# A change to a kernel

A Trainium2 kernel in raw Bass. Each change is traced through the code before it is run; then its result is given, and at the end why.

## The inputs

From the reference program:

~~~python
kernel_name = 'mk_gnn_resnorm_d2_gnn_r8_599f3b'
~~~

The reference program's inputs, by name, type and shape:

~~~text
x: float32 [12500, 64]
src: int32 [200000]
dst: int32 [200000]
L0_gnn_W1: float32 [64, 256]
L0_gnn_att_src1: float32 [4, 64]
L0_gnn_att_dst1: float32 [4, 64]
L0_gnn_b1: float32 [64]
L0_gnn_lW1: float32 [64, 64]
L0_gnn_lb1: float32 [64]
L0_gnn_W2: float32 [64, 256]
L0_gnn_att_src2: float32 [4, 64]
L0_gnn_att_dst2: float32 [4, 64]
L0_gnn_b2: float32 [64]
L0_gnn_lW2: float32 [64, 64]
L0_gnn_lb2: float32 [64]
L1_gnn_W_lin: float32 [128, 128]
L1_gnn_b_lin: float32 [128]
L1_gnn_W_out: float32 [64, 128]
L1_gnn_b_out: float32 [64]
~~~

## The kernel

This version passes the check below. Parts that the changes do not touch are left out, as marked.

~~~python
import math
from contextlib import ExitStack
from dataclasses import dataclass
import concourse.bass as bass
from concourse import mybir
F32 = mybir.dt.float32
I32 = mybir.dt.int32
BF16 = mybir.dt.bfloat16
ALU = mybir.AluOpType
ACT = mybir.ActivationFunctionType
AX = mybir.AxisListType
P = 128
RING = 6
@dataclass(frozen=True)
class Unit:
# ... lines 16 to 28 left out
    def below(self, u):
        return isinstance(self.q, int) and self.u < u
    def at_least(self, u):
        return isinstance(self.q, int) and self.u >= u
def unit(u):
    return Unit(u // RING, u % RING)
def build(nc, x, src, dst, W1, att_src1, att_dst1, b1, lW1, lb1, W2, att_src2, att_dst2, b2, lW2, lb2,
          W_lin, b_lin, W_out, b_out, out):
    N, D = x.shape
    E = src.shape[0]
    H = att_src1.shape[0]
    assert D == 64 and H == 4
    G = 12
    UE = G * P
    NU = -(-E // UE)
    FULL = E // UE
    LAST = E - FULL * UE
    LASTC = -(-LAST // P)
    W, HALO = 112, 48
    LO = [0, 3, 10, 16, 23, 30, 37, 44, 52, 59, 66, 74]
    HI = [13, 22, 32, 41, 50, 59, 68, 77, 85, 94, 103, 112]
    SUBS = [h - l for l, h in zip(LO, HI)]
    SUB = max(SUBS)
    THIRD = G // 3
    WIDE = [max(SUBS[THIRD * t:THIRD * t + THIRD]) for t in range(3)]
    assert NU == 131 and FULL == 130 and LASTC == 3 and HI[-1] == W
    SPAN = P + 2 * HALO
    EP = NU * UE
    NB = -(-N // P)
    NX = NB * P
    NT = N + P
# ... lines 60 to 62 left out
    GW, OW = D + 1 + H, H + D
    HALF = 72
    QUAD = 32
    RUNS = P // QUAD
# ... lines 67 to 69 left out
    NEG = -1e30
    OUTSIDE, BEFORE = 20000, -5
# ... lines 72 to 74 left out
    XLOADED, XSTORED = [16, 16, 16, 48], [32, 32, 32, 96]
    XGROUPS = [(b, min(b + 6, XB)) for b in range(0, XB, 6)]
# ... lines 77 to 82 stand in the diff
        if p == 2 and each3 is not None:
            each, tail = each3, tail3
        return 16 * each * c.q + 16 * (before + (tail if c.at_least(NU - 1) else each))
    def first_landed(p, c):
        return landed(p, c, 1, 1, 2, 2)
    def rest_landed(p, c):
        return landed(p, c, G - 1, LASTC - 1, G - 2, LASTC - 2)
# ... lines 90 to 94 left out
    with ctx:
        mem, x_prep, first, prep, late, banks = [ExitStack() for _ in range(6)]
        def sb(name, shape, dt=F32):
            return mem.enter_context(nc.sbuf_tensor(name, shape, dt))
        def sb_prep(name, shape, dt=F32):
            return prep.enter_context(nc.sbuf_tensor(name, shape, dt))
        def sb_x(name, shape, dt=F32):
            return x_prep.enter_context(nc.sbuf_tensor(name, shape, dt))
        def sb_over_x(name, shape, dt=F32):
            return first.enter_context(nc.sbuf_tensor(name, shape, dt))
        def sb_late(name, shape, dt=F32):
            return late.enter_context(nc.sbuf_tensor(name, shape, dt))
        def ps(name, shape):
            return banks.enter_context(nc.psum_tensor(name, shape, F32))
        def sem(name):
            return ctx.enter_context(nc.semaphore(name))
        flag = ctx.enter_context(nc.sbuf_tensor("flag", [1, 1], I32))
        def scratch(name, shape, dt=F32):
            return nc.dram_tensor(name, shape, dt).ap()
        dst_pad = scratch("dst_pad", [P + EP + 64], I32)
# ... lines 115 to 118 left out
        tab = [scratch("tab1", [NT, 2 * HALF]), scratch("tab2", [NT, 2 * HALF]), scratch("tab3", [NT, 4 * D])]
        halves = [t.rearrange("n (k c) -> (n k) c", k=2) for t in tab]
        sums_at = [scratch(f"sums_at{p}", [NX, H + H * (D + 1) if p < 2 else 3 * D]) for p in range(3)]
        ident = sb("ident", [P, P])
        ones = sb("ones", [P, P])
# ... lines 124 to 126 left out
        row_no = sb("row_no", [P, 1])
# ... lines 128 to 143 left out
        idx_all = sb("idx_all", [P, NU, G], I32)
# ... lines 145 to 155 stand in the diff
        cut = [sb(f"cut{k}", [P, SPAN + 1], BF16) for k in range(2)]
# ... lines 157 to 167 left out
        inv = sb("inv", [W, H])
# ... lines 169 to 174 stand in the diff
        inv_std = sb("inv_std", [W, 2])
        mean = sb("mean", [D + 1, W])
        x_in_sb = sb_x("x_in_sb", [XP, XB * D])
        x_tab = sb_x("x_tab", [XP, 2 * XPART, 2 * HALF])
        x_bias = sb_x("x_bias", [XP, OW])
# ... lines 180 to 189 left out
        prob3 = [sb_over_x(f"prob3{k}", [P, G, 2 * D]) for k in range(2)]
# ... lines 191 to 223 left out
        zeros = sb_prep("zeros", [P, 4 * D])
        prep.close()
        hot = [sb_late(f"hot{k}", [P, G, SUB]) for k in range(2)]
# ... lines 227 to 232 stand in the diff
        hot3 = [sb_late(f"hot3{k}", [P, G, W]) for k in range(2)]
        outer = [sb_late(f"outer{k}", [P, 2, 4 * QUAD]) for k in range(3)]
# ... lines 235 to 240 stand in the diff
        g_dst = sb_late("g_dst", [P, 3])
        g_src = sb_late("g_src", [P, 1], I32)
        g_at = sb_late("g_at", [P, 1], I32)
        g_to = sb_late("g_to", [P, 1], I32)
# ... lines 245 to 271 left out
        psum = ps("psum", [P, 4096])
        bank_t, bank_e, bank_s = psum[:, 0:1024], psum[:, 1024:2560], psum[:, 2560:3072]
        bank_h, bank_c = psum[:, 3072:3584], psum[:, 3584:4096]
# ... lines 275 to 293 left out
        extra = bank_c[0:W, 0:3 * D]
# ... lines 295 to 301 left out
        x_kept = sem("x_kept")
# ... lines 303 to 309 stand in the diff
        bias1_in = sem("bias1_in")
# ... lines 311 to 315 left out
        idx_made = sem("idx_made")
        x_turned = sem("x_turned")
# ... lines 318 to 324 stand in the diff
        runs_made = sem("runs_made")
# ... lines 326 to 331 left out
        cut_out = sem("cut_out")
# ... lines 333 to 341 stand in the diff
        first_in = [sem(f"first_in{s}") for s in range(RING)]
        rows_in = [sem(f"rows_in{s}") for s in range(RING)]
        own_in = [sem(f"own_in{k}") for k in range(RING)]
# ... lines 345 to 363 left out
        sums_kept = sem("sums_kept")
# ... lines 365 to 376 left out
        row_made = sem("row_made")
# ... lines 378 to 380 left out
        row_kept_a = sem("row_kept_a")
        row_kept_v = sem("row_kept_v")
        row_stored = sem("row_stored")
# ... lines 384 to 428 left out
        go = sem("go")
# ... lines 430 to 432 left out
        rows_of = (rows_g, rows_g, rows_e)
# ... lines 434 to 443 left out
        def prob3_of(c):
# ... lines 445 to 450 stand in the diff
            return mixed_end if c.at_least(NU - 1) else mixed
        def row_t_of(c):
            return bank_t[0:D, 0:W] if c.at_least(NU - 3) else row_t
        def sums_kept_in(c):
            return sums_end if c.at_least(NU - 1) else sums[:, :, :]
        TAIL = NU - 4
        def units(eng, end=NU):
# ... lines 458 to 467 left out
        NCH = -(-E // P)
# ... lines 469 to 534 left out
        def general_vector(dve):
# ... lines 536 to 542 left out
            def chunk(p, c):
# ... lines 544 to 570 left out
                done = c * (ch // H) + (2 * NCH if p == 2 else NCH * p)
# ... lines 572 to 695 left out
        def general_tensor(pe):
            pe.wait_ge(g_cleared, 16 * 3 * GB)
            for p in range(3):
                ch, sw = CH[p], SW[p]
                with pe.Fori(0, NCH) as c:
# ... lines 701 to 705 left out
                    done = c * (ch // H) + (2 * NCH if p == 2 else NCH * p)
# ... lines 707 to 752 left out
        def _(sp):
# ... lines 754 to 774 left out
            sp.dma_start(x_in_sb[0:XREST, (XB - 1) * D:XB * D], x[XP * (XB - 1):N, :]).then_inc(x_moved[-1], 16)
            sp.wait_ge(cleared, 5)
            sp.dma_start(cut_row[0:HALO].rearrange("(p e) -> p e", p=1), pad_b[0:1, 0:HALO]).then_inc(cut_out, 16)
# ... lines 778 to 785 stand in the diff
            sp.dma_start(w_next[0:D, 2 * H:2 * H + D], lW2).then_inc(weights_in, 16)
            sp.dma_start(w_next[D:D + 1, 2 * H:2 * H + D], lb2.rearrange("(a c) -> a c", a=1)).then_inc(weights_in, 16)
            sp.dma_start(bias_b[D:D + 1, :], b2.rearrange("(a c) -> a c", a=1)).then_inc(weights_in, 16)
            tab_rows = tab[0][0:XP * (XB - 1), :].rearrange("(p b) c -> p b c", p=XP)
            def store_x(k):
                e0, e1 = XPARTS[k]
                done = len([g for g in XGROUPS if g[0] < e1])
# ... lines 793 to 822 left out
            sp.dma_start(tab[0][XP * (XB - 1):N, :], x_tab[0:XREST, XB - 1 - e0, :]).then_inc(x_moved[-1], 16)
            for l, Wl in enumerate((W1, W2)):
                sp.dma_start(w_heads[l][0:D, :, 0:D], Wl.rearrange("k (h c) -> k h c", h=H)).then_inc(weights_in, 16)
            sp.wait_ge(base_in, 5)
# ... lines 827 to 836 stand in the diff
                if p < 2:
                    r = chunks(c) * H
                    sp.dma_start(cut[k][0:r, :], cut_rep.rearrange("c h e -> (c h) e")[bass.ds(G * H * c.u, r), :])\
                        .then_inc(cut_in[k], 32)
                else:
                    run = cut_row[bass.ds(UE * c.u, 1)]
# ... lines 843 to 853 left out
            def store(p, c):
# ... lines 855 to 857 left out
                at = base_of(c) if p < 2 else sp.value_load(low_i[0:1, bass.ds(c.u, 1)])
                sp.wait_ge(row_kept_v, n + 1)
                if p < 2:
                    sp.wait_ge(row_kept_a, n + 1)
                sp.sem_inc(go, 1)
                if not (p == 0 and c.below(1)):
# ... lines 864 to 870 stand in the diff
                if p == 2:
# ... lines 872 to 874 left out
                for u in range(2):
                    if p == 0 and u == 0:
# ... lines 877 to 883 stand in the diff
                for u in range(RING):
                    fetch_own(p, unit(u))
                sp.wait_ge(most_ready, NU * p + 1)
                sp.sem_inc(go, 1)
                fetch_cuts(p, unit(2))
                for c in units(sp):
# ... lines 890 to 895 left out
                    if not c.at_least(NU - 3):
                        sp.wait_ge(most_ready, n + 2)
                        sp.sem_inc(go, 1)
                        if p == 0 and c.below(4) and c.at_least(3):
                            sp.wait_ge(cut_spread, 16 * (len(SPREADS) - 1))
                        fetch_cuts(p, c.plus(3))
                    if p == 0 and c.below(3):
                        for i in range(2 * c.u + 1, min(2 * c.u + 3, len(SPREADS) - 1)):
# ... lines 904 to 910 stand in the diff
                            fetch_own(p, c.plus(RING - 1))
# ... lines 912 to 918 stand in the diff
            with sp.If(sp.value_load(flag[0:1, 0:1], min_val=0, max_val=1) > 0):
                general[0](sp)
        @block.gpsimd
        def _(pool):
            nc.gpsimd.memset(ident[:, :], 0.0).then_inc(consts_ready, 1)
            nc.gpsimd.memset(ones[:, :], 1.0).then_inc(consts_ready, 1)
# ... lines 925 to 927 left out
            nc.gpsimd.affine_select(out=ident[:, :], in_=ident[:, :], compare_op=ALU.not_equal, fill=1.0,
                                    base=0, pattern=[[-1, P]], channel_multiplier=1)\
                .then_inc(consts_ready, 1)
# ... lines 931 to 940 stand in the diff
                        for k in range(len(XLOADED)):
                            pool.wait_ge(x_moved[k], XSTORED[k])
                            pool.sem_inc(go, 1)
                    if p == 2 and not c.below(RING):
                        pool.wait_ge(share_ready, 4 * (n - RING + 1))
                        pool.wait_ge(own3_ready, c.u - 3)
                    pool.sem_inc(go, 1)
                    for j in range(chunks(c)):
                        if p < 2 and j == G - 1 and not c.below(RING):
                            pool.wait_ge(sums_ready, n - RING + 2)
                            pool.sem_inc(go, 1)
                        nc.gpsimd.indirect_dma_start(rows_of[p][:, G * c.s + j, 0:D] if raw else rows_of[p][:, G * c.s + j, :],
                                                     None, x if raw else halves[p],
                                                     bass.IndirectOffsetOnAxis(ap=idx_now[:, c.s, j:j + 1], axis=0))\
                            .then_inc(first_in[c.s] if j < (2 if p == 2 else 1) else rows_in[c.s], 16)
# ... lines 956 to 962 stand in the diff
                n = 2 * NU + u
                pool.wait_ge(row_kept_v, n + 1)
                if k == 0:
                    pool.wait_ge(row_stored, 32 * n)
                nc.gpsimd.indirect_dma_start(out, bass.IndirectOffsetOnAxis(ap=end_at[0:W, k:k + 1], axis=0),
                                             row_out[u % 2][:, :], None, bounds_check=N - 1, oob_is_err=False)\
# ... lines 969 to 972 left out
        def _(dve):
# ... lines 974 to 1114 left out
            done = 1
# ... lines 1116 to 1149 left out
            nc.vector.tensor_scalar(base_step[:, :], base_step[:, :], W + 0.5, None, ALU.is_gt, ALU.add,
                                    accum_out=outside[0:1, 9:10]).then_inc(test_step, 1)
            nc.vector.tensor_scalar(outside[0:1, 10:11], base_row[:, FULL - 2:FULL - 1], N - W + 0.5, None, ALU.is_gt)\
                .then_inc(test_step, 1)
            dve.wait_ge(test_step, 23)
            nc.vector.tensor_scalar(chunk_lo[0:1, 0:LASTC], chunk_lo[0:1, 0:LASTC], 0.0, None, ALU.is_lt, ALU.add,
                                    accum_out=outside[0:1, 6:7]).then_inc(test_step, 1)
# ... lines 1157 to 1163 stand in the diff
            dve.wait_ge(weights_ready, 14)
            for k in range(len(XLOADED)):
                dve.wait_ge(x_moved[k], XSTORED[k])
                dve.sem_inc(go, 1)
# ... lines 1168 to 1172 left out
            def runs_of_edges():
                for i in range(RUNS):
                    for k in range(RUNS):
                        to, at = slice(QUAD * i, QUAD * i + QUAD), slice(QUAD * k, QUAD * k + QUAD)
                        cs, js = slice(k, G, RUNS), slice(G // RUNS * i, G // RUNS * i + G // RUNS)
                        nc.vector.tensor_copy(idx_run[to, 0:FULL, cs], idx_all[at, 0:FULL, js]).then_inc(runs_made, 1)
                        nc.vector.tensor_tensor(rel_run[to, 0:FULL, cs], rel_all[at, 0:FULL, js],
                                                lo_c[at, js].unsqueeze(1).to_broadcast([QUAD, FULL, G // RUNS]), ALU.add)\
                            .then_inc(runs_made, 1)
                nc.vector.memset(prev_run[0:P - QUAD, :, :], 0.0).then_inc(runs_made, 1)
                for k in range(2):
                    at = P - 2 * QUAD + QUAD * k
                    nc.vector.tensor_copy(prev_run[P - QUAD:P, k, :], prev_all[at:at + QUAD, :]).then_inc(runs_made, 1)
            def segment_most(p, n, c, parts):
                dve.wait_ge(cut_in[c.k], cuts_loaded(p, c))
                for cuts, values, running, _ in parts:
                    done = nc.vector.tensor_tensor_scan(running, cuts[:, 0:-1], values, NEG, ALU.add, ALU.max)
                done.then_inc(upto_ready, 1)
                dve.wait_ge(upto_ready, n + 1)
                for cuts, _, running, to in parts:
                    span = running.shape[1]
                    done = nc.vector.tensor_tensor_scan(to[:, span - 1:HALO - 1:-1], cuts[:, span:HALO:-1],
# ... lines 1195 to 1233 left out
            def shares(n, c):
# ... lines 1235 to 1245 left out
                for k in range(1 if last else 3):
                    j0, w = THIRD * k, WIDE[k]
                    j1 = min(j0 + THIRD, chunks(c))
# ... lines 1249 to 1275 left out
            def norm_row(m, k, to_row, made):
                dve.wait_ge(std_ready, m + 1)
                nc.vector.reciprocal(inv_std[:, k:k + 1], std[:, k:k + 1]).then_inc(inv_std_ready, 1)
                dve.wait_ge(inv_std_ready, m + 1)
                nc.vector.tensor_scalar(to_row, mix[k][:, :], mean_var[k][:, 0:1], inv_std[:, k:k + 1], ALU.subtract, ALU.mult)\
                    .then_inc(made, 1)
            def row_front(p, c):
                n = NU * p + c.u
                dve.wait_ge(own_in[c.s], landed(p, c, 2, 2))
                if p == 0 and not c.below(1):
                    dve.wait_ge(row_made, n)
# ... lines 1287 to 1290 left out
            def row_norm(c):
# ... lines 1292 to 1317 stand in the diff
                if p == 0:
                    dve.wait_ge(outside_summed, 1)
                    nc.vector.tensor_reduce(outside_n[:, :], bank_c[0:1, 0:12], AX.X, ALU.add).then_inc(test_step, 1)
                    dve.wait_ge(test_step, 26)
# ... lines 1322 to 1327 stand in the diff
                    split_own(p, c.plus(2), 1)
# ... lines 1329 to 1334 left out
                        row_front(p, c.plus(-1))
# ... lines 1336 to 1352 stand in the diff
                one_hots(p, b)
# ... lines 1354 to 1462 left out
            dve.wait_ge(row_kept_a, 2 * NU)
# ... lines 1464 to 1469 stand in the diff
            last_most(unit(0))
# ... lines 1471 to 1511 left out
        def _(act):
# ... lines 1513 to 1518 left out
            for i in range(2):
                act.dma_start(w_pair[D * i:D * i + D, HALF * i + H:HALF * i + OW], lW1).then_inc(weights1_in, 16)
            act.dma_start(x_bias[:, H:OW], b1.partition_broadcast(XP)).then_inc(bias1_in, 16)
            act.dma_start(x_bias2[:, :], lb1.partition_broadcast(XP)).then_inc(bias1_in, 16)
            def stage_indices(p, c):
# ... lines 1524 to 1529 stand in the diff
                if not (p == 0 and c.below(1)):
                    act.wait_ge(hot_t_ready, n)
                e = P * chunks(c)
                nc.scalar.activation(away[:, 0:e], rel_t[:, UE * k:UE * k + e], ACT.Abs, bias=minus_row[0:W, 0:1]).then_inc(away_ready, 1)
                act.wait_ge(away_ready, n + 1)
                nc.scalar.activation((hot_b if p < 2 else hot_t)[k][:, 0:e], away[:, 0:e], ACT.Relu, bias=ones[0:W, 0:1], scale=-1.0)\
# ... lines 1536 to 1562 left out
            def deviation(m, k, then_exp=True):
                act.wait_ge(stats_ready, m + 1)
                nc.scalar.activation(std[:, k:k + 1], mean_var[k][:, 1:2], ACT.Sqrt, bias=eps[0:W, 0:1]).then_inc(std_ready, 1)
                if then_exp:
                    exp_again(m)
            def row_front(p, c):
                n = NU * p + c.u
                if p == 0:
# ... lines 1571 to 1577 stand in the diff
                for i in range(RUNS):
                    j, k = (LASTC * i + c) // RUNS, (LASTC * i + c) % RUNS
                    to, at = slice(QUAD * i, QUAD * i + QUAD), slice(QUAD * k, QUAD * k + QUAD)
                    nc.scalar.activation(idx_run[to, FULL, c:c + 1], idx_all[at, FULL, j:j + 1], ACT.Copy).then_inc(runs_made, 1)
                    nc.scalar.activation(rel_run[to, FULL, c:c + 1], rel_all[at, FULL, j:j + 1], ACT.Identity,
                                         bias=lo_c[at, j:j + 1]).then_inc(runs_made, 1)
# ... lines 1584 to 1588 left out
            def keep_sums(p, c):
                act.wait_ge(sums_ready, NU * p + c.u + 1)
                w = HI[chunks(c) - 1]
                nc.scalar.activation(sums_kept_in(c)[:, :, 0:w], summed[:, :, 0:w], ACT.Copy).then_inc(sums_kept, 1)
            def row_turn(p, c):
                act.wait_ge(row_turned, NU * p + c.u + 1)
                nc.scalar.activation(turned[0:D, 0:W], row_t_of(c), ACT.Copy).then_inc(row_copied, 1)
            def row_rest(p, c):
# ... lines 1597 to 1607 stand in the diff
                    if r >= 2:
                        act.wait_ge(coef_made, NXG + r - 1)
                    nc.scalar.activation(raw_t[r % 2], raw_turned[r % 2], ACT.Copy).then_inc(x_copied, 1)
                act.wait_ge(coef_made, NXG + 3 * u + 3)
                nc.scalar.activation(rows_g[:, G * u:G * u + G, D + 1:GW],
                                     raw_bank[u][:, 0:G * H].rearrange("p (j h) -> p j h", h=H), ACT.Copy).then_inc(x_kept, 1)
# ... lines 1614 to 1635 left out
            nc.scalar.activation(idx_all[:, P:NU, :].rearrange("p u j -> p j u"),
                                 bank_h[:, 0:G * LASTC].rearrange("p (j u) -> p j u", j=G),
                                 ACT.Identity, bias=ones[:, 0:1], scale=2.0).then_inc(idx_made, 1)
            act.wait_ge(idx_made, 4)
            for u in range(RAW, RING):
                stage_indices(0, unit(u))
            keep_x(8, NXG)
            act.wait_ge(prep_step, 52)
# ... lines 1644 to 1656 stand in the diff
                    if not c.below(1):
# ... lines 1658 to 1665 left out
                    if not c.at_least(NU - RING):
                        stage_indices(p, c.plus(RING))
                    if p == 1 and c.at_least(NU - 10) and not c.at_least(NU - 10 + LASTC):
# ... lines 1669 to 1675 stand in the diff
                one_hots_turned(p, c)
# ... lines 1677 to 1715 left out
            def keep_beside(c):
# ... lines 1717 to 1720 left out
                for i in range(RUNS):
                    here = slice(QUAD * i, QUAD * i + QUAD)
                    other, of, scale = slice(QUAD * i - QUAD, QUAD * i), c, 1.0
                    if i == 0:
                        other, scale = slice(P - QUAD, P), 0.0 if c.below(1) else 1.0
# ... lines 1726 to 1728 left out
                    other, of, scale = slice(QUAD * i + QUAD, QUAD * i + 2 * QUAD), c, 1.0
                    if i == RUNS - 1:
                        other, scale = slice(0, QUAD), 0.0 if alone else 1.0
                        of = c if alone else c.plus(1)
                    last = nc.scalar.activation(both[here, :, HALO + run_len:span], outer[of.s % 3][other, :, 0:HALO],
                                                ACT.Copy, scale=scale)
                last.then_inc(beside_kept, 1)
# ... lines 1736 to 1742 stand in the diff
            keep_beside(unit(0))
            def raise3(c):
                n, m = NU * p + c.u, chunks(c)
                act.wait_ge(logit_ready, n + 1)
                if not c.below(1) and not c.at_least(NU - 1):
# ... lines 1748 to 1769 left out
        def _(pe):
# ... lines 1771 to 1853 left out
            pe.wait_ge(rel_kept, 5)
# ... lines 1855 to 1861 stand in the diff
                pe.wait_ge(own_split, 4 * n + 4)
# ... lines 1863 to 1868 left out
            def fronts(p, c):
# ... lines 1870 to 1874 left out
                for i in range(3):
                    done = nc.tensor.transpose(fronts_of_three[0:m * H, P * i:P * i + P], cells[:, H * i:H * i + m * H],
                                               ident[:, :])
                done.then_inc(front_ready, 1)
                nc.tensor.matmul(added[:, 0:m, 0, :], ident[:, :], strip[:, 1:m + 1, :], start=False, stop=False,
                                 skip_group_check=True).then_inc(strip_used, 1)
# ... lines 1881 to 1885 left out
            def sums_of(n, c, mosts_of_next=False):
# ... lines 1887 to 1896 left out
                for j in range(chunks(c)):
# ... lines 1898 to 1901 left out
                    done = nc.tensor.matmul(summed[:, :, LO[j]:HI[j]], rows_g[:, at + j, 0:D + 1], of[:, j, :, 0:SUBS[j]],
# ... lines 1903 to 1905 left out
            def heads(p, n, c):
# ... lines 1907 to 1909 left out
                elif c.at_least(TAIL):
                    pe.wait_ge(mix_ready, n)
                for h in range(H):
                    done = nc.tensor.matmul(mixed_of(c)[:, h, :], sums_kept_in(c)[:, h, :], w_heads[p][:, h, :], start=True, stop=True)
                done.then_inc(mixed_ready, 1)
# ... lines 1915 to 1921 stand in the diff
                if not (p == 0 and c.below(1)):
                    pe.wait_ge(row_kept_v, NU * p + c.u)
                    pe.wait_ge(row_kept_a, NU * p + c.u)
                if p == 0:
                    nc.tensor.matmul(extra[:, 0:2 * H + D], turned[:, 0:W], w_next[:, :], start=True, stop=True)\
                        .then_inc(extra_made, 1)
# ... lines 1928 to 1934 stand in the diff
                for c in units(pe, TAIL):
# ... lines 1936 to 1977 left out
                turn_row(p, c)
# ... lines 1979 to 1984 stand in the diff
                pe.wait_ge(hot_t_ready, n + 1)
# ... lines 1986 to 1989 left out
                for j in range(chunks(c)):
                    done = nc.tensor.matmul(added3[:, j, :], hot_t[k][:, P * j:P * j + P], own3[c.s][:, 0:D],
                                            start=True, stop=True)
                done.then_inc(own3_ready, 1)
            def sums3(c):
# ... lines 1995 to 2004 left out
                for j in range(chunks(c)):
                    done = nc.tensor.matmul(summed3_of(c), prob3_of(c)[:, j, :], hot3[k][:, j, :],
# ... lines 2007 to 2029 left out
def kernel(**inputs):
# ... lines 2031 to 2039 left out
    shape = inputs['x'].shape
# ... lines 2041 to 2044 left out
~~~

## The check

Each version is built for the chip and then run in the instruction-level simulator with its race detector on. The run must end, and the outputs must be finite and agree with the reference within bounds. A version can fail by a data race, a semaphore race, a deadlock, NaN or inf, wrong values, a read of memory that it has not written, or a refusal by the build. The simulator fills memory that was never written with NaN and refuses most reads of bytes that still belong to an earlier tile.

## Change 1, to the kernel above

~~~diff
--- before.py
+++ after.py
@@ -77,6 +77,10 @@
     NXG = len(XGROUPS)
     assert XPART % 6 == 0
     RAW = 3
+    LATE = 3
+    NOWHERE = 2 * NT - 1
+    ZEROED = (P + LATE * W) // 4
+    assert 4 * ZEROED == P + LATE * W and ZEROED <= P
     SPREADS = [0, RING, 36, 68, 100, NU]
     def landed(p, c, each, tail, each3=None, tail3=None):
         before = p * (each * len(range(c.s, NU, RING)) - (each - tail if (NU - 1) % RING == c.s else 0))
@@ -145,11 +149,17 @@
         prev_all = sb("prev_all", [P, NU])
         base_i = sb("base_i", [1, NU + 1], I32)
         low_i = sb("low_i", [1, NU + 1], I32)
-        end_i = sb("end_i", [P, 2], I32)
-        end_f = sb("end_f", [P, 2])
+        end_i = sb("end_i", [P, LATE], I32)
+        end_f = sb("end_f", [P, LATE])
         end_at = sb("end_at", [P, 2], I32)
-        end_row = sb("end_row", [P, 2])
-        end_far = sb("end_far", [P, 1])
+        end_row = sb("end_row", [P, LATE])
+        fix_far = sb("fix_far", [P, LATE - 1])
+        fix_row = sb("fix_row", [P, LATE])
+        fix_bias = sb("fix_bias", [P, LATE])
+        fix_two = sb("fix_two", [P, 1])
+        idx_f = sb("idx_f", [P, 2, G])
+        idx_far = sb("idx_far", [P, 2, G])
+        idx_early = sb("idx_early", [P, 2, G], I32)
         pad_i = sb("pad_i", [P, 11], I32)
         idx_now = sb("idx_now", [P, RING, G], I32)
         own = [sb(f"own{k}", [W, 2 * HALF]) for k in range(RING)]
@@ -169,6 +179,7 @@
         has = sb("has", [W, RING])
         turned = sb("turned", [D + 1, P])
         row = [sb(f"row{k}", [W, 2 * HALF]) for k in range(2)]
+        row_end = sb("row_end", [W, 2 * HALF])
         stat = [sb(f"stat{k}", [W, 6]) for k in range(2)]
         mean_var = [sb(f"mean_var{k}", [W, 2]) for k in range(2)]
         std = sb("std", [W, 2])
@@ -227,6 +238,7 @@
         rel_t = sb_late("rel_t", [W, 2 * UE], BF16)
         own3 = [sb_late(f"own3{k}", [W, 2 * D]) for k in range(RING)]
         row3 = [sb_late(f"row3{k}", [W, 4 * D]) for k in range(2)]
+        row3_end = sb_late("row3_end", [W, 4 * D])
         rel_run = sb_late("rel_run", [P, NU, G])
         idx_run = sb_late("idx_run", [P, NU, G], I32)
         prev_run = sb_late("prev_run", [P, 2, NU])
@@ -235,6 +247,8 @@
         low = sb_late("low", [D, W])
         sums = sb_late("sums", [D + 1, H, W])
         mix = [sb_late(f"mix{k}", [W, D]) for k in range(2)]
+        with nc.sbuf_tensor("fix_hot", [W, LATE, UE], F32) as fix_hot:
+            pass
         SMAX = H + H * (D + 1)
         g_dst_i = sb_late("g_dst_i", [P, 2], I32)
         g_prev_i = sb_late("g_prev_i", [P, 1], I32)
@@ -303,7 +317,7 @@
         src0_in = sem("src0_in")
         end_in = sem("end_in")
         src_in = sem("src_in")
-        dst_copied = sem("dst_copied")
+        fills_out = sem("fills_out")
         dst_in = sem("dst_in")
         base_in = sem("base_in")
         weights1_in = sem("weights1_in")
@@ -318,7 +332,7 @@
         x_copied = sem("x_copied")
         coef_made = sem("coef_made")
         coef_kept = sem("coef_kept")
-        table1_out = sem("table1_out")
+        fix_ready = sem("fix_ready")
         prep_step = sem("prep_step")
         rel_made = sem("rel_made")
         rel_spread = sem("rel_spread")
@@ -333,9 +347,9 @@
         cut_spread = sem("cut_spread")
         rel_turned = sem("rel_turned")
         rel_kept = sem("rel_kept")
-        end_ready = sem("end_ready")
+        fix_made = sem("fix_made")
         test_step = sem("test_step")
-        outside_ready = sem("outside_ready")
+        fixed = sem("fixed")
         outside_summed = sem("outside_summed")
         flag_ready = sem("flag_ready")
         idx_staged = sem("idx_staged")
@@ -445,6 +459,15 @@
             return prob3_end if c.at_least(NU - 1) else prob3[c.k]
         def summed3_of(c):
             return summed3_end if c.at_least(NU - 1) else summed3
+        src_wide = prob3[0][0:W, :, :].rearrange("p c d -> p (c d)").bitcast(I32)
+        fix_away = prob3[1][0:W, :, :].rearrange("p c d -> p (c d)")
+        fix_banks = ((psum[:, 512:512 + 7 * HALF], bank_s[:, 0:5 * HALF]),
+                     (psum[:, 512:1024], bank_s[:, 0:512], bank_h[:, 0:512]))
+        fix_chunks = ((0, 7, G), (0, 4, 8, G))
+        def row_of(c):
+            return row_end if c.at_least(NU - 1) else row[c.k]
+        def row3_of(c):
+            return row3_end if c.at_least(NU - 1) else row3[c.k]
         def share_of(c):
             return (share_end, share_prev_end) if c.at_least(NU - 1) else (share, share_prev)
         def mixed_of(c):
@@ -778,8 +801,11 @@
             sp.dma_start(cut_row[HALO + EP:HALO + EP + 64].rearrange("(p e) -> p e", p=1), pad_b[0:1, 0:64])\
                 .then_inc(cut_out, 16)
             sp.wait_ge(prep_step, 9)
-            for t in range(3):
-                sp.dma_start(tab[t][N:NT, :], zeros[0:NT - N, 0:tab[t].shape[1]]).then_inc(table1_out, 16)
+            sp.dma_start(tab[0][N:NT, :], zeros[0:NT - N, 0:2 * HALF]).then_inc(fills_out, 16)
+            for t in (1, 2):
+                w = tab[t].shape[1]
+                sp.dma_start(tab[t][NT - 4 * ZEROED:NT, :].rearrange("(p r) c -> p r c", r=4),
+                             zeros[0:ZEROED, 0:w].unsqueeze(1).to_broadcast([ZEROED, 4, w])).then_inc(fills_out, 16)
             sp.dma_start(w_in[1][:, :], W2).then_inc(weights_in, 16)
             for k, a in enumerate((att_src2, att_dst2)):
                 sp.dma_start(att_in[1][k][:, :], a.rearrange("h c -> (h c)").partition_broadcast(D)).then_inc(weights_in, 16)
@@ -827,10 +853,10 @@
             def copy_dst():
                 sp.wait_ge(cleared, 7)
                 sp.dma_start(dst_pad[P:P + E].rearrange("(q e) -> q e", e=1250), dst.rearrange("(q e) -> q e", e=1250))\
-                    .then_inc(dst_copied, 16)
+                    .then_inc(fills_out, 16)
                 sp.dma_start(dst_pad[P + E:P + EP + 64].rearrange("(p e) -> p e", p=P), pad_i[:, 0:10])\
-                    .then_inc(dst_copied, 16)
-                sp.dma_start(dst_pad[0:P].rearrange("(p e) -> p e", p=P), pad_i[:, 10:11]).then_inc(dst_copied, 16)
+                    .then_inc(fills_out, 16)
+                sp.dma_start(dst_pad[0:P].rearrange("(p e) -> p e", p=P), pad_i[:, 10:11]).then_inc(fills_out, 16)
             def fetch_cuts(p, c):
                 k = c.k
                 run_len, span = run_of(c)
@@ -864,7 +890,7 @@
                     sp.wait_ge(row_stored, 32 * n)
                     sp.sem_inc(go, 1)
                 if p < 2:
-                    sp.dma_start(tab[p + 1][bass.ds(at, W), :], (row if p == 0 else row3)[k][:, :]).then_inc(row_stored, 32)
+                    sp.dma_start(tab[p + 1][bass.ds(at, W), :], (row_of(c) if p == 0 else row3_of(c))[:, :]).then_inc(row_stored, 32)
                 else:
                     sp.dma_start(out[bass.ds(at, W), :], row_out[k][:, :]).then_inc(row_stored, 32)
             for p in range(3):
@@ -877,7 +903,7 @@
                         sp.wait_ge(cut_spread, 16)
                     fetch_cuts(p, unit(u))
                 if p == 0:
-                    sp.wait_ge(table1_out, 48)
+                    sp.wait_ge(fills_out, 48)
                     for k in range(len(XLOADED)):
                         sp.wait_ge(x_moved[k], XSTORED[k])
                         sp.sem_inc(go, 1)
@@ -904,7 +930,8 @@
                             spread_cuts(i)
                     if p == 0 and c.below(4) and c.at_least(3):
                         copy_dst()
-                        sp.dma_start(end_i[:, :], bass.AP(dst.tensor, (FULL - 1) * UE, [[0, P], [UE, 2]])).then_inc(end_in, 16)
+                        sp.dma_start(end_i[:, :], bass.AP(dst.tensor, (NU - LATE) * UE, [[0, P], [UE, LATE]])).then_inc(end_in, 16)
+                        sp.dma_start(src_wide, src[0:UE].partition_broadcast(W)).then_inc(end_in, 16)
                     if not c.below(1):
                         store(p, c.plus(-1))
                         if not c.at_least(NU - RING + 1):
@@ -912,7 +939,7 @@
                 store(p, unit(NU - 1))
                 if p < 2:
                     sp.wait_ge(row_stored, 32 * NU * (p + 1))
-            sp.wait_ge(dst_copied, 48)
+            sp.wait_ge(fills_out, 96)
             sp.wait_ge(row_stored, 32 * (NU * 3 - 2))
             sp.wait_ge(tail_stored, 32)
             sp.wait_ge(flag_ready, 1)
@@ -931,10 +958,11 @@
             nc.gpsimd.memset(rows_g[:, 0:G * RAW, D:D + 1], 1.0).then_inc(consts_ready, 1)
             pool.wait_ge(consts_ready, 6)
             for p in range(3):
-                if p > 0:
-                    pool.wait_ge(row_stored, 32 * NU * p)
                 for c in units(pool):
                     n = NU * p + c.u
+                    if p > 0 and c.below(2):
+                        pool.wait_ge(row_stored, 32 * (NU * p if c.at_least(1) else NU * p - LATE))
+                        pool.sem_inc(go, 1)
                     raw = p == 0 and c.below(RAW)
                     pool.wait_ge(idx_staged, RAW if raw else n + 1)
                     if p == 0 and c.below(RAW + 1) and c.at_least(RAW):
@@ -956,7 +984,7 @@
                     if p < 2 and c.below(RING) and c.at_least(RING - 1):
                         pool.wait_ge(sums_ready, NU * p + 1)
                         pool.sem_inc(go, 1)
-            pool.wait_ge(end_ready, 2)
+            pool.wait_ge(prep_step, 73)
             pool.wait_ge(flag_ready, 1)
             outside_found = pool.value_load(flag[0:1, 0:1], min_val=0, max_val=1)
             for k, u in enumerate((FULL - 1, FULL)):
@@ -1157,7 +1185,6 @@
             nc.vector.tensor_scalar(chunk_hi[0:1, 0:LASTC], chunk_hi[0:1, 0:LASTC], -0.5, None, ALU.is_gt, ALU.add,
                                     accum_out=outside[0:1, 7:8]).then_inc(test_step, 1)
             dve.wait_ge(test_step, 25)
-            dve.sem_inc(outside_ready, 1)
             dve.wait_ge(rel_kept, 5)
             nc.vector.tensor_copy(col_no, col_f[:, :]).then_inc(rel_kept, 1)
             dve.wait_ge(rel_kept, 6)
@@ -1292,26 +1319,64 @@
                 n = NU + c.u
                 if not c.below(2):
                     dve.wait_ge(row_stored, 32 * (n - 1))
-                norm_row(c.u, c.k, row3[c.k][:, 2 * D:3 * D], row_made)
+                norm_row(c.u, c.k, row3_of(c)[:, 2 * D:3 * D], row_made)
             def row_rest(p, c):
                 n = NU * p + c.u
                 if p == 0:
                     dve.wait_ge(extra_made, n + 1)
-                    nc.vector.tensor_tensor(row[c.k][:, 0:OW], extra[:, H:2 * H + D], own[c.s][:, OW:2 * OW], ALU.add)\
+                    nc.vector.tensor_tensor(row_of(c)[:, 0:OW], extra[:, H:2 * H + D], own[c.s][:, OW:2 * OW], ALU.add)\
                         .then_inc(row_kept_v, 1)
                 else:
                     dve.wait_ge(row_kept_a, n + 1)
                     dve.wait_ge(row_made, n + 1)
-                    nc.vector.scalar_tensor_tensor(out=row3[c.k][:, D:2 * D], in0=extra[:, 2 * D:3 * D],
-                                                   scalar=has[:, c.s:c.s + 1], in1=row3[c.k][:, 2 * D:3 * D],
+                    nc.vector.scalar_tensor_tensor(out=row3_of(c)[:, D:2 * D], in0=extra[:, 2 * D:3 * D],
+                                                   scalar=has[:, c.s:c.s + 1], in1=row3_of(c)[:, 2 * D:3 * D],
                                                    op0=ALU.mult, op1=ALU.add).then_inc(row_kept_v, 1)
+            def early_indices(p, table, done):
+                nc.vector.tensor_copy(idx_f[:, p - 1, :], table[:, 0, :]).then_inc(prep_step, 1)
+                dve.wait_ge(prep_step, done + 1)
+                nc.vector.tensor_scalar(idx_far[:, p - 1, :], idx_f[:, p - 1, :], fix_two[:, 0:1], float(NOWHERE),
+                                        ALU.is_ge, ALU.mult).then_inc(prep_step, 1)
+                dve.wait_ge(prep_step, done + 2)
+                nc.vector.tensor_tensor(idx_early[:, p - 1, :], idx_f[:, p - 1, :], idx_far[:, p - 1, :], ALU.max).then_inc(idx_made, 1)
+            def late_nodes():
+                dve.wait_ge(end_in, 32)
+                nc.vector.tensor_copy(end_f[:, :], end_i[:, :]).then_inc(prep_step, 1)
+                dve.wait_ge(prep_step, 64)
+                nc.vector.tensor_scalar(end_row[:, :], end_f[:, :], row_no[:, 0:1], None, ALU.add).then_inc(prep_step, 1)
+                nc.vector.tensor_scalar(fix_two[:, :], end_f[:, 0:1], 2.0, None, ALU.mult).then_inc(prep_step, 1)
+                dve.wait_ge(prep_step, 66)
+                nc.vector.tensor_tensor(fix_far[:, :], end_row[:, 0:LATE - 1], end_f[:, 1:LATE], ALU.is_ge).then_inc(prep_step, 1)
+                nc.vector.tensor_copy(fix_row[:, LATE - 1:LATE], end_row[:, LATE - 1:LATE]).then_inc(prep_step, 1)
+                dve.wait_ge(prep_step, 68)
+                nc.vector.scalar_tensor_tensor(out=fix_row[:, 0:LATE - 1], in0=fix_far[:, :], scalar=4.0 * OUTSIDE,
+                                               in1=end_row[:, 0:LATE - 1], op0=ALU.mult, op1=ALU.add).then_inc(prep_step, 1)
+                dve.wait_ge(prep_step, 69)
+                nc.vector.tensor_scalar(fix_bias[:, :], fix_row[:, :], -1.0, None, ALU.mult).then_inc(prep_step, 1)
+                nc.vector.tensor_copy(end_at[:, :], fix_row[:, LATE - 2:LATE]).then_inc(prep_step, 1)
+                dve.wait_ge(idx_made, 4)
+                early_indices(1, idx_all, 71)
+                nc.vector.memset(row_end[:, OW:HALF], 0.0).then_inc(prep_step, 1)
+                nc.vector.memset(row_end[:, HALF + D:HALF + D + 1], 1.0).then_inc(prep_step, 1)
+                nc.vector.memset(row_end[:, HALF + GW:2 * HALF], 0.0).then_inc(prep_step, 1)
+            def add_late(p):
+                rows_0 = rows_of[p]
+                dve.wait_ge(first_in[0], first_landed(p, unit(0)))
+                dve.wait_ge(rows_in[0], rest_landed(p, unit(0)))
+                dve.wait_ge(fix_made, p)
+                for bank, j0, j1 in zip(fix_banks[p - 1], fix_chunks[p - 1], fix_chunks[p - 1][1:]):
+                    nc.vector.tensor_tensor(rows_0[:, j0:j1, :], rows_0[:, j0:j1, :],
+                                            bank.rearrange("p (j c) -> p j c", j=j1 - j0), ALU.add).then_inc(fixed, 1)
             nc.vector.memset(sums_last, 0.0).then_inc(cleared, 1)
             for p in range(2):
+                if p == 1:
+                    runs_of_edges()
+                    dve.wait_ge(runs_made, 2 * RUNS * RUNS + 3)
+                    early_indices(2, idx_run, 76)
+                    add_late(p)
                 for u in range(2):
                     for step in range(4):
                         split_own(p, unit(u), step)
-                if p == 1:
-                    runs_of_edges()
                 one_hots(p, unit(0))
                 first_most(p, unit(0))
                 logits(NU * p, unit(0))
@@ -1322,6 +1387,8 @@
                     nc.vector.tensor_scalar(flag[:, :], outside_n[:, :], 1.0, None, ALU.min).then_inc(flag_ready, 1)
                 for c in units(dve, TAIL):
                     n = NU * p + c.u
+                    if p == 0 and c.at_least(NU - 11) and c.below(NU - 10):
+                        late_nodes()
                     shares(n, c)
                     split_own(p, c.plus(2), 0)
                     one_hots(p, c.plus(1))
@@ -1336,17 +1403,6 @@
                     logits(n + 1, c.plus(1))
                     if p == 1 and not c.below(1):
                         row_norm(c.plus(-1))
-                if p == 0:
-                    dve.wait_ge(end_in, 16)
-                    nc.vector.tensor_copy(end_f[:, :], end_i[:, :]).then_inc(prep_step, 1)
-                    dve.wait_ge(prep_step, 64)
-                    nc.vector.tensor_scalar(end_row[:, :], end_f[:, :], row_no[:, 0:1], None, ALU.add).then_inc(prep_step, 1)
-                    dve.wait_ge(prep_step, 65)
-                    nc.vector.tensor_scalar(end_far[:, :], end_row[:, 0:1], end_f[:, 1:2], 4.0 * OUTSIDE, ALU.is_ge, ALU.mult)\
-                        .then_inc(prep_step, 1)
-                    nc.vector.tensor_copy(end_at[:, 1:2], end_row[:, 1:2]).then_inc(end_ready, 1)
-                    dve.wait_ge(prep_step, 66)
-                    nc.vector.tensor_tensor(end_at[:, 0:1], end_row[:, 0:1], end_far[:, :], ALU.add).then_inc(end_ready, 1)
                 a, b, c, d = [unit(u) for u in range(TAIL, NU)]
                 n = NU * p + TAIL
                 shares(n, a)
@@ -1464,6 +1520,8 @@
             nc.vector.tensor_copy(col_no3, col_f[:, :]).then_inc(test_step, 1)
             dve.wait_ge(test_step, 27)
             one_hots3(unit(0))
+            add_late(2)
+            dve.wait_ge(fixed, 5)
             turn_begins(unit(0))
             turn_stops(unit(0))
             turn_begins(unit(1))
@@ -1524,6 +1582,23 @@
                 m = chunks(c)
                 nc.scalar.activation(idx_now[:, c.s, 0:m], of_unit(idx_all if p < 2 else idx_run, c)[:, 0:m], ACT.Copy)\
                     .then_inc(idx_staged, 1)
+            def stage_early(p):
+                act.wait_ge(idx_made, 4 + p)
+                nc.scalar.activation(idx_now[:, 0, :], idx_early[:, p - 1, :], ACT.Copy).then_inc(idx_staged, 1)
+            def late_one_hots(p, w):
+                done = 2 * (LATE * p + w)
+                if p == 0 and w == 0:
+                    act.wait_ge(end_in, 32)
+                    act.wait_ge(prep_step, 73)
+                else:
+                    act.wait_ge(fix_ready, done)
+                if p == 1 and w == 0:
+                    act.wait_ge(fix_made, 1)
+                edges = src_wide if p == 0 else src_wide.rearrange("k (i j a) -> k j i a", i=RUNS, a=QUAD)
+                nc.scalar.activation(fix_away if p == 0 else fix_away.rearrange("k (j i a) -> k j i a", i=RUNS, a=QUAD),
+                                     edges, ACT.Abs, bias=fix_bias[0:W, w:w + 1]).then_inc(fix_ready, 1)
+                act.wait_ge(fix_ready, done + 1)
+                nc.scalar.activation(fix_hot[:, w, :], fix_away, ACT.Relu, bias=ones[0:W, 0:1], scale=-1.0).then_inc(fix_ready, 1)
             def one_hots_turned(p, c):
                 n, k = NU * p + c.u, c.k
                 act.wait_ge(rel_in, loads(p, c))
@@ -1571,7 +1646,7 @@
                     act.wait_ge(mix_ready, n + 1)
                     if not c.below(2):
                         act.wait_ge(row_stored, 32 * (n - 1))
-                    nc.scalar.activation(row[c.k][:, HALF:HALF + D], mix[c.k][:, :], ACT.Relu).then_inc(row_made, 1)
+                    nc.scalar.activation(row_of(c)[:, HALF:HALF + D], mix[c.k][:, :], ACT.Relu).then_inc(row_made, 1)
                 else:
                     deviation(n - NU, c.k, not c.at_least(TAIL))
             def last_runs(c):
@@ -1597,11 +1672,11 @@
                 n = NU * p + c.u
                 if p == 0:
                     act.wait_ge(row_kept_v, n + 1)
-                    nc.scalar.activation(row[c.k][:, HALF + D + 1:HALF + GW], extra[:, 0:H], ACT.Copy).then_inc(row_kept_a, 1)
+                    nc.scalar.activation(row_of(c)[:, HALF + D + 1:HALF + GW], extra[:, 0:H], ACT.Copy).then_inc(row_kept_a, 1)
                 else:
                     act.wait_ge(extra_made, n + 1)
-                    nc.scalar.activation(row3[c.k][:, 3 * D:4 * D], extra[:, 0:D], ACT.Copy)
-                    nc.scalar.activation(row3[c.k][:, 0:D], extra[:, D:2 * D], ACT.Copy, scale=-1.0).then_inc(row_kept_a, 1)
+                    nc.scalar.activation(row3_of(c)[:, 3 * D:4 * D], extra[:, 0:D], ACT.Copy)
+                    nc.scalar.activation(row3_of(c)[:, 0:D], extra[:, D:2 * D], ACT.Copy, scale=-1.0).then_inc(row_kept_a, 1)
             def raw_coefs(u):
                 for r in range(3 * u, 3 * u + 3):
                     act.wait_ge(x_turned, NXG + r + 1)
@@ -1644,13 +1719,15 @@
             act.wait_ge(rel_out, 32)
             for p in range(2):
                 if p == 1:
-                    for u in range(RING):
+                    for u in range(1, RING):
                         stage_indices(p, unit(u))
                 one_hots_turned(p, unit(0))
                 one_hots_turned(p, unit(1))
                 if p == 0:
                     for u in range(RAW):
                         raw_coefs(u)
+                if p == 1:
+                    act.wait_ge(fixed, 2)
                 strip_of(p, unit(0))
                 raise_logits(p, unit(0))
                 for c in units(act, TAIL):
@@ -1669,7 +1746,11 @@
                         last_runs(c.u - (NU - 10))
                     if not c.below(1):
                         row_front(p, c.plus(-1))
+                    for w in range(LATE):
+                        if c.at_least(NU - 10 + 2 * w) and c.below(NU - 9 + 2 * w):
+                            late_one_hots(p, w)
                 a, b, c, d = [unit(u) for u in range(TAIL, NU)]
+                stage_early(p + 1)
                 row_turn(p, a.plus(-2))
                 keep_sums(p, a.plus(-1))
                 row_rest(p, a.plus(-2))
@@ -1736,7 +1817,7 @@
             p = 2
             act.wait_ge(runs_made, 2 * RUNS * (RUNS + LASTC) + 3)
             act.wait_ge(rel_spread, 16 * NU)
-            for u in range(RING):
+            for u in range(1, RING):
                 stage_indices(p, unit(u))
             one_hots_turned(p, unit(0))
             one_hots_turned(p, unit(1))
@@ -1855,7 +1936,7 @@
             pe.wait_ge(base_in, 2)
             raw_coefs(2)
             pe.wait_ge(x_kept, NXG + 2)
-            pe.wait_ge(outside_ready, 1)
+            pe.wait_ge(test_step, 25)
             nc.tensor.matmul(bank_c[0:1, 0:12], ones[:, 0:1], outside[:, :], start=True, stop=True).then_inc(outside_summed, 1)
             def own_part(p, c):
                 n, k = NU * p + c.u, c.k
@@ -1915,7 +1996,7 @@
             def turn_row(p, c):
                 pe.wait_ge(row_made, NU * p + c.u + 1)
                 pe.sem_inc(go, 1)
-                nc.tensor.transpose(row_t_of(c), row[c.k][:, HALF:HALF + D] if p == 0 else row3[c.k][:, 2 * D:3 * D], ident[0:W, 0:W])\
+                nc.tensor.transpose(row_t_of(c), row_of(c)[:, HALF:HALF + D] if p == 0 else row3_of(c)[:, 2 * D:3 * D], ident[0:W, 0:W])\
                     .then_inc(row_turned, 1)
             def extend_row(p, c):
                 pe.wait_ge(row_copied, NU * p + c.u + 1)
@@ -1928,7 +2009,24 @@
                 else:
                     nc.tensor.matmul(extra[:, :], turned[:, 0:W], w_edge[:, :], start=True, stop=True)\
                         .then_inc(extra_made, 1)
+            def late_rows(p):
+                n = NU * (p + 1)
+                pe.wait_ge(fix_ready, 2 * LATE * (p + 1))
+                pe.wait_ge(sums_kept, n)
+                pe.wait_ge(row_kept_v, n)
+                pe.wait_ge(row_kept_a, n)
+                for w in range(LATE):
+                    c = unit(NU - LATE + w)
+                    late = row_of(c)[:, HALF:2 * HALF] if p == 0 else row3_of(c)[:, 2 * D:4 * D]
+                    for bank, j0, j1 in zip(fix_banks[p], fix_chunks[p], fix_chunks[p][1:]):
+                        at = bank.rearrange("p (j c) -> p j c", j=j1 - j0)
+                        for j in range(j0, j1):
+                            done = nc.tensor.matmul(at[:, j - j0, :], fix_hot[:, w, P * j:P * j + P], late, start=w == 0 and j == j0, stop=w == LATE - 1,
+                                                    skip_group_check=True)
+                done.then_inc(fix_made, 1)
             for p in range(2):
+                if p == 1:
+                    pe.wait_ge(fixed, 2)
                 own_part(p, unit(0))
                 fronts(p, unit(0))
                 mosts(NU * p, unit(0))
@@ -1979,6 +2077,7 @@
                 extend_row(p, c)
                 turn_row(p, d)
                 extend_row(p, d)
+                late_rows(p)
             def own_part3(c):
                 n, k = 2 * NU + c.u, c.k
                 pe.wait_ge(own_in[c.s], landed(2, c, 2, 2))
~~~

### Trace

1. Hunks in order.
- Constants: `LATE = 3`, `NOWHERE = 2 * NT - 1`, `ZEROED` = (128+336)/4 = 116.
- Tiles: `end_i`, `end_f` and `end_row` widened, `fix_*`, `idx_f/far/early`, `row_end`, `row3_end`, and `fix_hot` [112,3,1536] released at once.
- Semaphores: `dst_copied` and `table1_out` merge into `fills_out`; `fix_ready`, `fix_made`, `fixed` are new; `outside_ready` and `end_ready` go.
- Views: `src_wide`, `fix_away` over `prob3`; `fix_banks`; `row_of`, `row3_of`.
- SP: larger zero fills, `src_wide` load, stores through `row_of`.
- Pool: unit 0 of p=1,2 starts at `32 * (NU*p - LATE)`; `prep_step` 73 replaces `end_ready`.
- DVE: `late_nodes`, `early_indices`, `add_late`; `runs_of_edges` moved up.
- ACT: `stage_early`, `late_one_hots`, wait on `fixed`.
- PE: `test_step` 25, `late_rows`, wait on `fixed`.

2. `fills_out`. SP issues three fills (48) and waits 48 before any `store(p, c)`. `copy_dst` adds 48 more only at unit 3, which SP issues after that wait, so 48 can be met only by the fills, and the final wait is 96. Fill rows run from NT-464 = N-336 to NT; `zeros` is [P,256], widths 144 and 256, 116 partitions. The destination is DRAM, so the (p r) split is legal.

3. Could the early gather read a row still being stored? `row_stored` ≥ 32*128 means units 0..127 landed, since every store waits `32 * n` for its predecessors. Units 128..130 store rows from `end_f[0]` upward. Indices are 2*src+1; `is_ge` against 2*`end_f[0]` and `max` with 2*NT-1 sends those to the second half of row NT-1. The last store reaches at most N+111, below N+127, so that row keeps its zeros. Touched rows are disjoint. A detector that took the whole table as read would object; the old tail scatters into `out` are made disjoint by far rows, with a `row_stored` wait only at k=0, which suggests that rows are what count, though lines 969-972 are left out.

4. Counters of `late_nodes`: `end_f` brings `prep_step` to 64; `end_row`, `fix_two` 66; `fix_far`, the copy 68; `fix_row` 69; `fix_bias`, `end_at` 71; `early_indices(1, …, 71)` 72 and 73; three memsets 76. `early_indices(2, …, 76)` gives 77 and 78. Each wait matches. `idx_made` goes 4, 5, 6; ACT waits 5 and 6. `end_in` totals 32. Pool's 73 follows `end_at` at 71. Both waits deleted with `end_ready` and `end_in` 16 are replaced.

5. Does `late_nodes` run at all? It needs unit 120 to have an integer q. Unit 121 (NU-10) is already selected statically by ACT, and 120 and 121 share q = 20. Closed as far as the printed lines go; the body of `units` is left out.

6. `idx_now[:, 0, :]` is rewritten by `stage_early`. Slot 0 last held unit 126. ACT reaches this after iteration 126, where staging c+6 = 132 would sit in the old rhythm, so it inherits that protection. Counts: 131 staged, then 132; Pool waits n+1 = 132. Later loops start at 1, so no count is doubled.

7. Gather destination, slot 0. For p=1, `rows_g` columns 0..11 last served unit 126; the stored row of unit 127 implies its sums are done. For p=2 `rows_e` is 128 wide; even if it shared the base of `rows_g`, 12*128*4 = 6144 bytes would reach into slots 0 and 1 only (3456 each), and slot 2, unit 128, starts at 6912. The actual placement is left out.

8. `late_rows`. Banks: columns 512..1015 are seven chunks of 72 in bank 1; 360 columns in bank 5; for p=1 four chunks of 128 in banks 1, 5, 6. Start is set only at w=0, j=j0 of each bank. The Trainium skill's PSUM page says such a first matmul clears the whole bank's bits, later columns overwrite, then w=1,2 add. Exactly what is wanted. Waits on `sums_kept`, `row_kept_v`, `row_kept_a` at `NU * (p + 1)` finish the pass's sums and rows before these banks are reused.

9. Sources. Units 128, 129, 130 sit in `row[0]`, `row[1]`, `row_end`, so none overwrites another. `row_end` columns 68..71, 136 and 141..143 come from the memsets; 0..67, 72..135 and 137..140 from the row code. `row3_end` is written in all four D blocks. No NaN column multiplies a zero one-hot.

10. One-hots. `fix_row` moves nodes owned by a later unit far away, so each node matches once. For p=1 the view e = 384i+32j+a must agree with `idx_run`: partition 32i+a, chunk k+4jj copies `idx_all` partition 32k+a, chunk 3i+jj, which is edge 384i+128jj+32k+a. Equal. `fix_away` waits on its former Relu by `fix_ready` 2,4,…; `fix_hot` waits `fix_made` 1 in pass 1.

11. `src_wide` over old x tiles: SP waited `x_moved` at `XSTORED` before the loop, so the x table was stored. `prob3` is declared for the third pass; its first use there follows `add_late(2)`, which waits `fix_made` 2. Whether a tile in lines 245-271 lies over `fix_hot` and is live is left out; the visible ones are `g_*`, of the flagged path.

12. Is `add_late(1)` ordered with its readers? `fixed` reaches 2; PE and ACT wait 2 before `own_part` and `strip_of`. DVE's own `logits` follow the PE and ACT products, so transitively ordered. In pass 2 DVE itself waits 5. Each addition has one PSUM input, legal for VectorE by the Trainium skill's PSUM page.

13. PE has no `fixed` wait in pass 2. Does `own_part3(unit(0))` write banks 1, 5 or 6 while DVE reads them? It writes `added3`, 768 columns; its definition is left out. The correction avoids `bank_e` although three banks there would fit 1536 columns exactly, which is consistent with `added3` there. `sums3` needs probabilities that follow `fixed` 5. Open only in the unseen line.

14. Cycles: `add_late(1)` needs the gather (stored 128 rows, `stage_early`) and `late_rows(0)`, all pass-0 work; PE's wait on `fixed` comes after `late_rows`. DVE needs no pass-1 PE work first. No loop of waits. PE's `test_step` 25 is also sound, since 26 follows its own matmul.

15. Forecast: no fault met on the printed lines. The riskiest access is the early gather beside the last three stores, closed by `ALU.max` onto row NT-1; next is `added3` against DVE's PSUM reads. A pass is expected.

Verdict before the run: it passes the check (chance of passing: 75 in 100).

### Result

The version passed the check. It also gave the right result on a Trainium2 chip.

## Why change 1 passed

A near version was refused by the build:

~~~text
AssertionError: matmul: the stationary operand (lhsT) lowers to [[4608, 112], [384, 4], [1, 32]], which must be a [K, M] pattern with exactly one free dimension (got 3 dims including the partition dim); slice or rearrange lhsT so its free dims merge (the compiler back end: "RHS AP can only have one free dimension")
  line 2135, in kernel: build(nc, *args)
  line 1840, in build: @block.tensor
  line 2074, in _: late_rows(p)
  line 2018, in late_rows: done = nc.tensor.matmul(at[:, j - j0, :], hot_of, late, start=w == 0 and j == j0, stop=w == LATE - 1,
~~~

From that version to this one:

~~~diff
--- before.py
+++ after.py
@@ -80,4 +80,6 @@
     LATE = 3
     NOWHERE = 2 * NT - 1
+    ZEROED = (P + LATE * W) // 4
+    assert 4 * ZEROED == P + LATE * W and ZEROED <= P
     SPREADS = [0, RING, 36, 68, 100, NU]
     def landed(p, c, each, tail, each3=None, tail3=None):
@@ -800,6 +802,9 @@
                 .then_inc(cut_out, 16)
             sp.wait_ge(prep_step, 9)
-            for t in range(3):
-                sp.dma_start(tab[t][N:NT, :], zeros[0:NT - N, 0:tab[t].shape[1]]).then_inc(fills_out, 16)
+            sp.dma_start(tab[0][N:NT, :], zeros[0:NT - N, 0:2 * HALF]).then_inc(fills_out, 16)
+            for t in (1, 2):
+                w = tab[t].shape[1]
+                sp.dma_start(tab[t][NT - 4 * ZEROED:NT, :].rearrange("(p r) c -> p r c", r=4),
+                             zeros[0:ZEROED, 0:w].unsqueeze(1).to_broadcast([ZEROED, 4, w])).then_inc(fills_out, 16)
             sp.dma_start(w_in[1][:, :], W2).then_inc(weights_in, 16)
             for k, a in enumerate((att_src2, att_dst2)):
@@ -1581,11 +1586,17 @@
                 act.wait_ge(idx_made, 4 + p)
                 nc.scalar.activation(idx_now[:, 0, :], idx_early[:, p - 1, :], ACT.Copy).then_inc(idx_staged, 1)
-            def late_one_hots(w):
-                act.wait_ge(end_in, 32)
-                act.wait_ge(prep_step, 73)
-                if w > 0:
-                    act.wait_ge(fix_ready, 2 * w)
-                nc.scalar.activation(fix_away, src_wide, ACT.Abs, bias=fix_bias[0:W, w:w + 1]).then_inc(fix_ready, 1)
-                act.wait_ge(fix_ready, 2 * w + 1)
+            def late_one_hots(p, w):
+                done = 2 * (LATE * p + w)
+                if p == 0 and w == 0:
+                    act.wait_ge(end_in, 32)
+                    act.wait_ge(prep_step, 73)
+                else:
+                    act.wait_ge(fix_ready, done)
+                if p == 1 and w == 0:
+                    act.wait_ge(fix_made, 1)
+                edges = src_wide if p == 0 else src_wide.rearrange("k (i j a) -> k j i a", i=RUNS, a=QUAD)
+                nc.scalar.activation(fix_away if p == 0 else fix_away.rearrange("k (j i a) -> k j i a", i=RUNS, a=QUAD),
+                                     edges, ACT.Abs, bias=fix_bias[0:W, w:w + 1]).then_inc(fix_ready, 1)
+                act.wait_ge(fix_ready, done + 1)
                 nc.scalar.activation(fix_hot[:, w, :], fix_away, ACT.Relu, bias=ones[0:W, 0:1], scale=-1.0).then_inc(fix_ready, 1)
             def one_hots_turned(p, c):
@@ -1736,8 +1747,7 @@
                     if not c.below(1):
                         row_front(p, c.plus(-1))
-                    if p == 0:
-                        for w in range(LATE):
-                            if c.at_least(NU - 10 + 2 * w) and c.below(NU - 9 + 2 * w):
-                                late_one_hots(w)
+                    for w in range(LATE):
+                        if c.at_least(NU - 10 + 2 * w) and c.below(NU - 9 + 2 * w):
+                            late_one_hots(p, w)
                 a, b, c, d = [unit(u) for u in range(TAIL, NU)]
                 stage_early(p + 1)
@@ -2002,5 +2012,5 @@
             def late_rows(p):
                 n = NU * (p + 1)
-                pe.wait_ge(fix_ready, 2 * LATE)
+                pe.wait_ge(fix_ready, 2 * LATE * (p + 1))
                 pe.wait_ge(sums_kept, n)
                 pe.wait_ge(row_kept_v, n)
@@ -2012,9 +2022,5 @@
                         at = bank.rearrange("p (j c) -> p j c", j=j1 - j0)
                         for j in range(j0, j1):
-                            if p == 0:
-                                hot_of = fix_hot[:, w, P * j:P * j + P]
-                            else:
-                                hot_of = fix_hot[:, w, :].rearrange("k (i j a) -> k j i a", i=RUNS, a=QUAD)[:, j, :, :]
-                            done = nc.tensor.matmul(at[:, j - j0, :], hot_of, late, start=w == 0 and j == j0, stop=w == LATE - 1,
+                            done = nc.tensor.matmul(at[:, j - j0, :], fix_hot[:, w, P * j:P * j + P], late, start=w == 0 and j == j0, stop=w == LATE - 1,
                                                     skip_group_check=True)
                 done.then_inc(fix_made, 1)
~~~

The pass-1 correction is where this could most easily have broken. The rows it corrects, gathered in pass 2, follow `idx_run`, so the one-hots must be in run order before they serve as the stationary operand.

The near version permuted inside the matmul: `hot_of = fix_hot[:, w, :].rearrange("k (i j a) -> k j i a", ...)[:, j, :, :]`. The build refused it because lhsT lowered to `[[4608, 112], [384, 4], [1, 32]]`: four runs of 32 elements, 384 apart, which cannot merge into one free dimension. The message itself states the rule: a [K, M] pattern with exactly one free dimension.

This version moves the permutation to ScalarE. `late_one_hots(p, w)` reads `src_wide` and writes `fix_away` through the `k j i a` view in pass 1, and the matmul takes `fix_hot[:, w, P * j:P * j + P]`, 128 adjacent elements.

Building the one-hots again comes with two guards on `fix_hot`, both printed. `act.wait_ge(fix_made, 1)` keeps pass 1 from overwriting `fix_hot` before the pass-0 matmuls have finished. `pe.wait_ge(fix_ready, 2 * LATE * (p + 1))` asks for 6, then 12, which matches two increments for each of three units per pass.

The near version also zeroed only `tab[t][N:NT, :]`; its run stopped at the build and shows nothing about that difference.

The trace in hindsight. The forecast was right. Steps 8 and 10 carry it: start flags, the run-order view and the `fix_made` wait. Neither tests the operand rule that refused the near version; step 8 checks banks and flags, not lhsT's single free dimension.

Step 5 holds as far as the printed lines go: with `RING = 6`, 120 = 6·20 and 121 = 6·20 + 1 share q = 20, and the old ACT code does select 121 statically, though it acts on it only for p == 1. As the step says, its conclusion rests on the left-out body of `units`.

Steps 7, 11 and 13 rest on left-out placements of `rows_e`, `fix_hot`'s neighbours and `added3`; step 13 guesses. Step 3 leaves open how the detector treats an indirect read. The check and chip runs met no failure at any of these.

To carry over. When a change permutes data for a matmul, lower the lhsT slice to its steps and counts and check that one free dimension remains. If an earlier elementwise instruction does the permuting instead, recount the waits that guard its reused buffer.
